# A change to a kernel

A Trainium2 kernel in Tile. Each change is traced through the code before it is run; then its result is given, and at the end why.

## The inputs

From the reference program:

~~~python
kernel_name = 'mk_gnn_preln_d1_gnn_r8_4a04e2'
_drawn_inputs = setup_inputs
def setup_inputs(seed: int=0):
    np.random.seed(seed)
    _w = jnp.asarray
    def _rec_inputs():
        import jax
        import jax.numpy as jnp
        _gk = jax.random.key(seed)
        x = -0.0003713 + 1 * jax.random.normal(jax.random.fold_in(_gk, 1), (12500, 128), jnp.float32)
        src = jax.random.randint(jax.random.fold_in(_gk, 2), (200000,), 0, 12500, jnp.int32)
        dst = jnp.minimum((12500 * jax.random.uniform(jax.random.fold_in(_gk, 3), (200000,)) ** 2.0).astype(jnp.int32), 99999)
        _o = jnp.argsort(dst, stable=True)
        src = src[_o]
        dst = dst[_o]
        edge_type_4 = jax.random.randint(jax.random.fold_in(_gk, 12), (200000,), 0, 4, jnp.int32)
        return (x, src, dst, edge_type_4)
    x, src, dst, edge_type_4 = _rec_inputs()
    def _L0_gnn_setup():
        import jax, jax.numpy as jnp
        import numpy as np
        N_NODES = 12500
        N_EDGES = 75000
        IN_FEATS = 128
        OUT_FEATS = 128
        N_ETYPES = 4
        key = jax.random.key(seed)
        k_x, k_ei, k_et, k_w, k_b = jax.random.split(key, 5)
        x = jax.random.normal(k_x, (N_NODES, IN_FEATS), dtype=jnp.float32)
        edge_index = jax.random.randint(k_ei, (2, N_EDGES), 0, N_NODES, dtype=jnp.int64)
        edge_types = jax.random.randint(k_et, (N_EDGES,), 0, N_ETYPES, dtype=jnp.int64)
        W = jax.random.normal(k_w, (N_ETYPES, IN_FEATS, OUT_FEATS), dtype=jnp.float32) * (1.0 / np.sqrt(IN_FEATS))
        b = jax.random.normal(k_b, (N_ETYPES, OUT_FEATS), dtype=jnp.float32) * 0.01
        return {'x': x, 'edge_index': edge_index, 'edge_types': edge_types, 'W': W, 'b': b}
    _L0_gnn_all = _L0_gnn_setup()
    _L0_gnn_in = {k: v for k, v in _L0_gnn_all.items() if k in ('W', 'b')}
    del _L0_gnn_all
    return {'x': x, 'src': src, 'dst': dst, 'edge_type_4': edge_type_4, 'L0_gnn_W': _L0_gnn_in['W'], 'L0_gnn_b': _L0_gnn_in['b']}
def setup_inputs(seed=0):
    import zlib
    import numpy as np
    out = dict(_drawn_inputs(seed))
    spreads = {}
    factors = {'L0_gnn_b': 2.754}
    for name, (base, spread) in spreads.items():
        noise = np.random.default_rng([zlib.crc32(name.encode()), seed]).standard_normal(out[name].shape)
        drawn = base * np.exp(spread * noise) if base else spread * noise
        out[name] = jnp.asarray(drawn.astype(out[name].dtype))
    for name, factor in factors.items():
        out[name] = (out[name] * factor).astype(out[name].dtype)
    return out
~~~

## The kernel

This version passes the check below. Parts that the changes do not touch are left out, as marked.

~~~python
from contextlib import ExitStack
import concourse.bass as bass
import concourse.tile as tile
from concourse import mybir
from concourse._compat import with_exitstack
from concourse.masks import make_identity
F32 = mybir.dt.float32
BF16 = mybir.dt.bfloat16
F16 = mybir.dt.float16
I32 = mybir.dt.int32
AF = mybir.ActivationFunctionType
ALU = mybir.AluOpType
AX = mybir.AxisListType
PSUM = bass.MemoryType.PSUM
DRAM = bass.MemoryType.DRAM
DVE = mybir.EngineType.DVE
P = 128
EPS = 1e-5
XG = 8
G = 16
SG = 4
WIN = 32
RAW = 8
ROOM = 12
DENSE = 3
VBMAX = 48
HB = 4
OB = 4
HG = 8
@with_exitstack
def kernel_body(
    ctx: ExitStack,
    tc: tile.TileContext,
# ... lines 34 to 40 left out
):
    nc = tc.nc
    N, D = x.shape
    E = src.shape[0]
    NT, _, DO = w.shape
    assert D == P and DO == P
    NW = -(-N // P)
    T = -(-E // P)
    TB = -(-T // P)
    NFULL = E // P
    REST = E - NFULL * P
    D3 = 3 * D
    N3 = 3 * NT
    NC = NW * P + WIN
    assert NT * WIN == P
    C0 = DENSE * P
    E0 = C0 * P
    TM = T - C0
    BM = TB - DENSE
    q = E0 / E
    ND = int(N * q**2 + 5 * 2 * q * N * (q * (1 - q) / E) ** 0.5) // 8 * 8 + 8
# ... lines 62 to 67 left out
    NS = starts_of[-1]
    def window_of(c):
        a_node = E * ((((c + G) * P / E) ** 2 + 1 / N) ** 0.5 - (c + G) * P / E)
        return next((n for n in (16, 24) if (n - 1) * a_node > P + 6 * P**0.5), WIN)
    virtual = [(k, d) for k in range(0, len(levels), 2) for d in range(levels[k])]
    VB = -(-len(virtual) // -(-len(virtual) // VBMAX))
    NB = NW * NT
    NL = N - (P - 1) * NW
    assert 0 < NL < NW
    def rows_of(j):
        return min(P, N - j * P)
    def load_nodes(t, j0, j1):
        n = j1 - j0
        if j1 <= NL:
            nc.sync.dma_start(t[:, :n, :], bass.AP(x.tensor, x.offset + j0 * D, [[NW * D, P], [D, n], [1, D]]))
        else:
            rows = x[: (P - 1) * NW, :].rearrange("(p j) d -> p j d", j=NW)
            nc.sync.dma_start(t[: P - 16, :n, :], rows[: P - 16, j0:j1, :])
            nc.sync.dma_start(t[P - 16 : P - 1, :n, :], rows[P - 16 :, j0:j1, :])
            nc.sync.dma_start(t[P - 1 :, :n, :], x[:n, :].rearrange("(p j) d -> p j d", p=1))
    def edge_rows(t, a, q0, q1, rest):
        nf = min(q1, NFULL // P)
        if nf < q1:
            nc.vector.memset(t[:, nf - q0, :], rest)
            nr = NFULL - nf * P
            if nr:
                nc.sync.dma_start(t[:nr, nf - q0, :], a[nf * P * P : NFULL * P].rearrange("(p e) -> p e", e=P))
            if REST:
                nc.sync.dma_start(
                    t[nr : nr + 1, nf - q0, :REST], a[NFULL * P :].rearrange("(p e) -> p e", p=1)
                )
        if nf > q0:
            nc.sync.dma_start(
                t[:, : nf - q0, :], a[q0 * P * P : nf * P * P].rearrange("(b p e) -> p b e", p=P, e=P)
            )
    const = ctx.enter_context(tc.tile_pool(name="const", bufs=1))
    dram = ctx.enter_context(tc.tile_pool(name="dram", bufs=1, space=DRAM))
    htab = dram.tile([P * NW, D3], BF16, name="htab")
    sums = dram.tile([NW * P + 2 * P, DO], F32, name="sums")
    srcT = const.tile([P, BM, P], I32, name="srcT")
    keyT = const.tile([P, BM, P], F32, name="keyT")
    brow = const.tile([1, TM], I32, name="brow")
    acc = const.tile([P, NC], F32, name="acc")
    wsb = const.tile([P, NT, DO], F32, name="wsb")
    b12 = const.tile([N3, DO], BF16, name="b12")
    flag = const.tile([P, 1], I32, name="flag")
    mid = ExitStack()
    hpool = mid.enter_context(tc.tile_pool(name="rows", bufs=5))
    opool = mid.enter_context(tc.tile_pool(name="onehots", bufs=2))
    spool = mid.enter_context(tc.tile_pool(name="typed", bufs=2))
    x_ps = mid.enter_context(tc.tile_pool(name="x_ps", bufs=3, space=PSUM))
    s_ps = mid.enter_context(tc.tile_pool(name="s_ps", bufs=3, space=PSUM))
    y_ps = mid.enter_context(tc.tile_pool(name="y_ps", bufs=1, space=PSUM))
    a_ps = mid.enter_context(tc.tile_pool(name="a_ps", bufs=1, space=PSUM))
    early = ExitStack()
    whats = ExitStack()
    wpool = whats.enter_context(tc.tile_pool(name="what", bufs=1))
    prep = early.enter_context(tc.tile_pool(name="prep", bufs=2))
    npool = early.enter_context(tc.tile_pool(name="nodes", bufs=2))
    ident = const.tile([P, P], F32, name="ident")
    make_identity(nc, ident)
    ends = const.tile([P, BM, 2], F32, name="ends")
    wide_from = [next((m for m in range(0, TM, G) if window_of(C0 + m) >= n), TM) for n in (24, 32)]
    row_i = const.tile([P, BM], I32, name="row_i")
    nc.gpsimd.iota(row_i, pattern=[[P, BM]], base=0, channel_multiplier=1)
    rowf = const.tile([P, BM], F32, name="rowf")
    nc.vector.tensor_copy(rowf, row_i)
    span = const.tile([P, BM], F32, name="span")
    more = const.tile([P, BM], F32, name="more")
    nc.vector.tensor_scalar(span, rowf, wide_from[0] - 0.5, 8.0, ALU.is_gt, ALU.mult)
    nc.vector.tensor_scalar(more, rowf, wide_from[1] - 0.5, 8.0, ALU.is_gt, ALU.mult)
    nc.vector.tensor_add(span, span, more)
    nc.vector.tensor_single_scalar(span, span, 16.0, op=ALU.add)
    QB = 4
    def prep_edges(q0, q1):
        n = q1 - q0
        m0, m1 = q0 - DENSE, q1 - DENSE
        si = prep.tile([P, QB, P], I32, name="si")
        edge_rows(si, src, q0, q1, 0)
        ty = prep.tile([P, QB, P], I32, name="ty")
        edge_rows(ty, etype, q0, q1, NT)
        di = prep.tile([P, QB, P], I32, name="di")
        edge_rows(di, dst, q0, q1, 0)
        if q1 * P > NFULL and REST:
            r = NFULL % P
            nc.sync.dma_start(
                di[r : r + 1, n - 1, REST:], dst[E - (P - REST) :].rearrange("(p e) -> p e", p=1)
            )
        sf = prep.tile([P, QB, P], F32, name="sf")
        nc.vector.tensor_copy(sf[:, :n], si[:, :n])
        pg = x_ps.tile([P, QB, P], F32, name="pt")
        for q in range(n):
            nc.tensor.transpose(pg[:, q, :], sf[:, q, :], ident)
        (nc.scalar.copy if m0 == 0 else nc.vector.tensor_copy)(srcT[:, m0:m1, :], pg[:, :n, :])
        first = prep.tile([P, QB], F32, name="first")
        nc.vector.tensor_copy(first[:, :n], di[:, :n, 0])
        rel = prep.tile([P, QB, P], F32, name="rel")
        for q in range(n):
            nc.vector.tensor_scalar(rel[:, q, :], di[:, q, :], first[:, q : q + 1], None, ALU.subtract)
        key = prep.tile([P, QB, P], F32, name="key")
        for q in range(n):
            nc.vector.scalar_tensor_tensor(
                key[:, q, :], ty[:, q, :], span[:, m0 + q : m0 + q + 1], rel[:, q, :], op0=ALU.mult, op1=ALU.add
            )
        pk = x_ps.tile([P, QB, P], F32, name="pt")
        for q in range(n):
            nc.tensor.transpose(pk[:, q, :], key[:, q, :], ident)
        nc.scalar.copy(keyT[:, m0:m1, :], pk[:, :n, :])
        nc.vector.tensor_reduce(ends[:, m0:m1, 0], rel[:, :n], AX.X, ALU.max)
        nc.vector.tensor_sub(ends[:, m0:m1, 0], ends[:, m0:m1, 0], span[:, m0:m1])
        nc.vector.tensor_reduce(ends[:, m0:m1, 1], rel[:, :n], AX.X, ALU.min)
    warm = const.tile([1, 1], F32, name="warm")
    nc.vector.memset(warm, 0.0)
    nc.scalar.copy(warm, warm)
    prep_edges(DENSE, DENSE + 1)
    first0 = const.tile([P, DENSE], F32, name="first0")
    what = wpool.tile([P, 4, DENSE, P], F16, name="what")
    def prep_dense():
        si = prep.tile([P, QB, P], I32, name="si")
        edge_rows(si, src, 0, DENSE, 0)
        ty = prep.tile([P, QB, P], I32, name="ty")
        edge_rows(ty, etype, 0, DENSE, 0)
        di = prep.tile([P, QB, P], I32, name="di")
        edge_rows(di, dst, 0, DENSE, 0)
        n = slice(0, DENSE)
        nc.vector.tensor_copy(first0, di[:, n, 0])
        nc.vector.tensor_scalar(what[:, 0], di[:, n], 1.0, 2047.0, ALU.add, ALU.min)
        lo = prep.tile([P, QB, P], I32, name="sf")
        nc.vector.tensor_single_scalar(lo[:, n], si[:, n], float(-(-(1 << 16) // NW)), op=ALU.mult)
        nc.vector.tensor_single_scalar(lo[:, n], lo[:, n], 16, op=ALU.arith_shift_right)
        bk = prep.tile([P, QB, P], F32, name="rel")
        nc.vector.scalar_tensor_tensor(bk[:, n], lo[:, n], float(-NW), si[:, n], op0=ALU.mult, op1=ALU.add)
        over = prep.tile([P, QB, P], F32, name="key")
        nc.vector.tensor_single_scalar(over[:, n], bk[:, n], -0.5, op=ALU.is_lt)
        nc.vector.tensor_sub(what[:, 1], lo[:, n], over[:, n])
        nc.vector.scalar_tensor_tensor(bk[:, n], over[:, n], float(NW), bk[:, n], op0=ALU.mult, op1=ALU.add)
        nc.vector.tensor_single_scalar(what[:, 3], ty[:, n], 1.0, op=ALU.add)
        nc.vector.scalar_tensor_tensor(what[:, 2], bk[:, n], float(NT), what[:, 3], op0=ALU.mult, op1=ALU.add)
    iota_i = const.tile([P, P], I32, name="iota_i")
    nc.gpsimd.iota(iota_i, pattern=[[1, P]], base=0, channel_multiplier=0)
    iota_b = const.tile([P, P], BF16, name="iota_b")
    nc.vector.tensor_copy(iota_b, iota_i)
    iota_f = const.tile([P, P], F32, name="iota_f")
    nc.vector.tensor_copy(iota_f, iota_i)
    iota_d = prep.tile([P, NB], I32, name="iota_d", bufs=1)
    nc.gpsimd.iota(iota_d, pattern=[[1, NB]], base=1, channel_multiplier=0)
    cidx_i = const.tile([P, DENSE], I32, name="cidx_i")
    nc.gpsimd.iota(cidx_i, pattern=[[P, DENSE]], base=0, channel_multiplier=1)
    cidx = const.tile([P, DENSE], F32, name="cidx")
    nc.vector.tensor_copy(cidx, cidx_i)
    iota_n = const.tile([P, NB], F16, name="iota_n")
    nc.vector.tensor_copy(iota_n, iota_d)
    ones_h = const.tile([P, P], F16, name="ones_h")
    nc.vector.memset(ones_h, 1.0)
    ones_b = const.tile([P, 3], BF16, name="ones_b")
    nc.vector.memset(ones_b, 1.0)
    ones = const.tile([P, P], F32, name="ones")
    nc.vector.memset(ones, 1.0)
    eps = const.tile([P, 1], F32, name="eps")
    nc.vector.memset(eps, EPS)
    pick = const.tile([P, NT, N3], BF16, name="pick")
# ... lines 229 to 231 left out
            nc.vector.memset(pick[:, t, c * NT + t : c * NT + t + 1], 1.0)
    pick_f = const.tile([P, NT, N3], F32, name="pick_f")
    nc.vector.tensor_copy(pick_f, pick)
    def normalize(xt, h, n, r, what):
        mv = what.tile([P, G, 2], F32, name="mv")
        rstd = what.tile([P, G], F32, name="rstd")
        nmr = what.tile([P, G], F32, name="nmr")
        for k in range(n):
            st = what.tile([P, 6], F32, name="st")
            nc.vector.bn_stats(st[:r], xt(k))
            nc.vector.bn_aggr(mv[:r, k, :], st[:r])
        nc.scalar.activation(rstd[:r, :n], mv[:r, :n, 1], AF.Sqrt, bias=eps[:r], scale=1.0)
        nc.vector.reciprocal(rstd[:r, :n], rstd[:r, :n])
        nc.vector.scalar_tensor_tensor(
            nmr[:r, :n], mv[:r, :n, 0], -1.0, rstd[:r, :n], op0=ALU.mult, op1=ALU.mult
        )
        for k in range(n):
            nc.scalar.activation(h(k), xt(k), AF.Relu, bias=nmr[:r, k : k + 1], scale=rstd[:r, k : k + 1])
    def table(j0, j1, r):
        n = j1 - j0
        xt = npool.tile([P, XG, D], F32, name="xt")
        load_nodes(xt, j0, j1)
        h = npool.tile([P, XG, D], F32, name="h")
        h3 = npool.tile([P, XG, 3, D], BF16, name="h3")
        normalize(lambda k: xt[:r, k, :], lambda k: h[:r, k, :], n, r, npool)
        nc.scalar.copy(h3[:r, :n, 0, :], h[:r, :n, :])
        nc.vector.tensor_sub(h[:r, :n, :], h[:r, :n, :], h3[:r, :n, 0, :])
        nc.scalar.copy(h3[:r, :n, 1, :], h[:r, :n, :])
        nc.vector.tensor_sub(h3[:r, :n, 2, :], h[:r, :n, :], h3[:r, :n, 1, :])
        nc.sync.dma_start(
            htab.rearrange("(p j) f -> p j f", j=NW)[:, j0:j1, :], h3[:, :n].rearrange("p j c d -> p j (c d)")
        )
    tables = []
    for j0, j1 in ((0, NL), (NL, NW)):
        for j in range(j0, j1, XG):
            tables.append((j, min(j + XG, j1), P))
    srcf = srcT.rearrange("p b e -> p (b e)")
    keyf = keyT.rearrange("p b e -> p (b e)")
    def gather(t0, g, table, width):
        got = []
        for h0 in range(0, g, HG):
            hm = hpool.tile([P, HG * D3], BF16, name="hm")
            rows = hm if table is htab else hm.bitcast(F32)
            for i in range(h0, min(h0 + HG, g)):
                nc.gpsimd.indirect_dma_start(
                    out=rows[:, (i - h0) * width : (i - h0 + 1) * width],
                    out_offset=None,
                    in_=table,
                    in_offset=bass.IndirectOffsetOnAxis(ap=srcf[:, t0 + i : t0 + i + 1], axis=0),
                )
            got.append(rows)
        return lambda i, c, n: got[i // HG][:, (i % HG * n + c) * D : (i % HG * n + c + 1) * D]
    def sum_up(t0, g, rows, raw):
        win = window_of(C0 + t0)
        K = NT * win
        if raw:
            oh = npool.tile([P, G, P], F32, name="ohf")[:, :, :K]
            normalize(lambda k: rows(k, 0, 1), lambda k: rows(k, 0, 1), g, P, npool)
        else:
            oh = opool.tile([P, G, P], BF16, name="oh")[:, :, :K]
        for i in range(g):
            nc.vector.tensor_scalar(
                oh[:, i, :], (iota_f if raw else iota_b)[:, :K], keyf[:, t0 + i : t0 + i + 1], None, ALU.is_equal
            )
        sb = spool.tile([P, G * P], F32, name="sb")[:, : G * K].rearrange("p (g t n) -> p g t n", g=G, t=NT)
        nparts = 1 if raw else 3
        for i0 in range(0, g, SG):
            i1 = min(i0 + SG, g)
            ps = s_ps.tile([P, SG, P], F32, name="ps")[:, :, :K]
            for i in range(i0, i1):
                for c in range(nparts):
                    nc.tensor.matmul(
                        ps[:, i - i0, :],
                        rows(i, c, nparts),
                        oh[:, i, :],
                        start=(c == 0),
                        stop=(c == nparts - 1),
                    )
            nc.scalar.copy(sb[:, i0:i1].rearrange("p g t n -> p g (t n)"), ps[:, : i1 - i0, :])
            yield i1 / g
        ohv = oh.rearrange("p g (t n) -> p g t n", t=NT)
        pc = s_ps.tile([N3, G * WIN], F32, name="ps")[:, : G * win].rearrange("p (g n) -> p g n", g=G)
        for t in range(NT):
            nc.tensor.matmul(
                pc[:, :g, :], (pick_f if raw else pick)[:, t, :], ohv[:, :g, t, :], start=(t == 0), stop=(t == NT - 1)
            )
        cnt = spool.tile([N3, G * WIN], BF16, name="cnt")[:, : G * win].rearrange("p (g n) -> p g n", g=G)
        nc.scalar.copy(cnt[:, :g], pc[:, :g])
        py = y_ps.tile([P, G * WIN], F32, name="py")[:, : G * win].rearrange("p (g n) -> p g n", g=G)
        nc.tensor.matmul(py[:, :g, :], b12, cnt[:, :g, :], start=True, stop=False)
        for t in range(NT):
            nc.tensor.matmul(py[:, :g, :], wsb[:, t, :], sb[:, :g, t, :], start=False, stop=(t == NT - 1))
        _, at = nc.values_load_multi_w_load_instructions(
            brow[0:1, t0 : t0 + g],
            engines=[DVE],
            min_val=0,
            max_val=NC - WIN,
            skip_runtime_bounds_check_because="the row is clamped to this range on the chip",
        )
        for i in range(g):
            to = acc[:, bass.ds(at[i], win)]
            nc.vector.tensor_tensor(to, to, py[:, i, :], ALU.add)
    def put_out(j0, j1):
        nf = min(j1, N // P) - j0
        xt = outp.tile([P, XG, D], F32, name="xo")
        o = xt
        if nf:
            nc.sync.dma_start(xt[:, :nf, :], x[j0 * P : (j0 + nf) * P, :].rearrange("(j p) d -> p j d", p=P))
        if j0 + nf < j1:
            r = rows_of(j1 - 1)
            nc.sync.dma_start(xt[:r, nf, :], x[(j1 - 1) * P :, :])
        for q0 in range(j0, j1, SG):
            q1 = min(q0 + SG, j1)
            pt = x_ps.tile([P, SG, DO], F32, name="pt")
            for j in range(q0, q1):
                r = rows_of(j)
                nc.tensor.transpose(pt[:r, j - q0, :], acc[:, j * P : j * P + r], ident)
            for r, a0, a1 in ((P, q0, min(q1, j0 + nf)), (rows_of(j1 - 1), max(q0, j0 + nf), q1)):
                if a1 > a0:
                    nc.vector.tensor_add(
                        o[:r, a0 - j0 : a1 - j0, :], pt[:r, a0 - q0 : a1 - q0, :], xt[:r, a0 - j0 : a1 - j0, :]
                    )
        if nf:
            nc.sync.dma_start(out[j0 * P : (j0 + nf) * P, :].rearrange("(j p) d -> p j d", p=P), o[:, :nf, :])
        if j0 + nf < j1:
            nc.sync.dma_start(out[(j1 - 1) * P :, :], o[: rows_of(j1 - 1), nf, :])
    flushes = []
    for j0 in range(0, NW, XG):
        for ja, jb in ((j0, min(j0 + XG, NW)),) if j0 + XG < NW - XG else ((j0, j0 + XG // 2), (j0 + XG // 2, j0 + XG)):
            jb = min(jb, NW)
            if jb > ja:
                flushes.append((ja, jb, T * (min(jb * P, N) / N) ** 0.5 + ROOM - C0))
    sizes = [G] * (TM // G)
    r = TM % G
    sizes += [r - r // 3, r // 3] if r > 3 else [r] if r else []
    starts = [sum(sizes[:i]) for i in range(len(sizes))]
    plan = []
    for t0, g in zip(starts, sizes):
        for ja, jb, c in flushes:
            if t0 < c <= t0 + g < TM:
                plan.append((t0 + g, jb * P))
    bounds = list(plan)
    def check_all():
        bad = const.tile([P, 2], F32, name="bad")
        hi = const.tile([P, 2], F32, name="hi")
        nc.vector.tensor_reduce(hi[:, 0:1], ends[:, :, 0], AX.X, ALU.max)
        nc.vector.tensor_reduce(hi[:, 1:2], ends[:, :, 1], AX.X, ALU.min)
        nc.vector.tensor_single_scalar(bad[:, 0:1], hi[:, 0:1], -0.5, op=ALU.is_gt)
        nc.vector.tensor_single_scalar(bad[:, 1:2], hi[:, 1:2], -0.5, op=ALU.is_lt)
        low = const.tile([1, len(bounds)], F32, name="low")
        for k, (c, n) in enumerate(bounds):
            nc.vector.tensor_reduce(low[:, k : k + 1], brow[0:1, c:TM], AX.X, ALU.min)
            nc.vector.tensor_single_scalar(low[:, k : k + 1], low[:, k : k + 1], n - 0.5, op=ALU.is_lt)
        many = const.tile([P, 2], F32, name="many")
        nc.vector.tensor_reduce(many[:, 0:1], bad, AX.X, ALU.add)
        late = const.tile([1, 1], F32, name="late")
        nc.vector.tensor_reduce(late, low, AX.X, ALU.add)
        nc.vector.tensor_add(many[0:1, 0:1], many[0:1, 0:1], late)
        twice = const.tile([P, 1], F32, name="twice")
        nc.vector.tensor_single_scalar(twice, seen[:, 1:2], 1.5, op=ALU.is_gt)
        nc.vector.tensor_add(many[:, 0:1], many[:, 0:1], twice)
        nc.vector.tensor_copy(many[:, 1:2], seen[:, 0:1])
        pb = x_ps.tile([P, 2], F32, name="pt")
        nc.tensor.matmul(pb, ones, many, start=True, stop=True)
        sums_ok = const.tile([P, 2], F32, name="sums_ok")
        nc.vector.tensor_single_scalar(sums_ok[:, 0:1], pb[:, 0:1], 0.5, op=ALU.is_gt)
        nc.vector.tensor_single_scalar(sums_ok[:, 1:2], pb[:, 1:2], float(E0), op=ALU.not_equal)
        nc.vector.tensor_reduce(flag, sums_ok, AX.X, ALU.max)
    def make_slots():
        nc.vector.memset(seen, 0.0)
        with tc.tile_pool(name="dix", bufs=1) as dix:
            dcol = dix.tile([P, ND], F32, name="dcol")
            for a in range(0, ND, NB):
                z = min(a + NB, ND)
                nc.vector.tensor_single_scalar(dcol[:, a:z], iota_n[:, : z - a], a - 1.0, op=ALU.add)
            at = dix.tile([P, ND], F32, name="at")
            nth = dix.tile([P, ND], F32, name="nth")
            for a in range(0, ND, 512):
                z = min(a + 512, ND)
                pq = x_ps.tile([P, 512], F32, name="pt")
                for j in range(DENSE):
                    below = dix.tile([P, 512], F16, name="below", bufs=2)
# ... lines 414 to 427 left out
            qa = dix.tile([P, NS], F32, name="qa")
            d1 = dix.tile([P, NS], F32, name="d1")
# ... lines 430 to 434 left out
            tyT = dix.tile([P, NS], F32, name="tyT")
            both = dix.tile([P, 512], F32, name="both")
            def pick_out(q, a, z):
                n = z - a
                sels = []
                for j in range(DENSE):
                    sel = dix.tile([P, 512], F16, name="sel", bufs=DENSE)
# ... lines 442 to 445 left out
                for v in range(4):
                    pv = x_ps.tile([P, 512], F32, name="pt")
# ... lines 448 to 451 left out
                    if v == 0:
                        mask = dix.tile([P, 512], F32, name="mask", bufs=2)
# ... lines 454 to 478 left out
            bf3 = dix.tile([3, NT, DO], F32, name="bf3")
            nc.sync.dma_start(bf3.rearrange("p t o -> p (t o)"), b.rearrange("t o -> (t o)").partition_broadcast(3))
            bs3 = dix.tile([3, NT, DO], F32, name="bs3")
            for c in range(3):
                bh3 = dix.tile([3, NT, DO], BF16, name="bh3")
# ... lines 484 to 490 left out
            b3 = dix.tile([3, NT, DO], BF16, name="b3")
            nc.vector.tensor_copy(b3, bs3)
            cnt3 = dix.tile([3, NT, NS], BF16, name="cnt3")
            for a in range(0, NS, 512):
                z = min(a + 512, NS)
                for t in range(NT):
                    is_t = dix.tile([P, 512], BF16, name="is_t", bufs=2)
                    nc.vector.tensor_single_scalar(is_t[:, : z - a], tyT[:, a:z], t + 1.0, op=ALU.is_equal)
                    pn = x_ps.tile([3, 512], F32, name="pt")
                    nc.tensor.matmul(pn[:, : z - a], ones_b, is_t[:, : z - a], start=True, stop=True)
                    nc.scalar.copy(cnt3[:, t, a:z], pn[:, : z - a])
            for a in range(0, ND, 512):
                z = min(a + 512, ND)
                pn = x_ps.tile([P, 512], F32, name="pt")
# ... lines 505 to 515 left out
    def dense_work():
        for v0 in range(0, len(virtual), VB):
            vs = virtual[v0 : v0 + VB]
            nv = len(vs)
            counts = dense.tile([P, NW, VB * NT], BF16, name="counts")
            todo = []
            for i, (k, d) in enumerate(vs):
                todo.append((i, starts_of[k] + d, True, not (k + 1 < len(levels) and d < levels[k + 1])))
                if not todo[-1][3]:
                    todo.append((i, starts_of[k + 1] + d, False, True))
            for s0 in range(0, len(todo), OB):
                part = todo[s0 : s0 + OB]
                o1 = ohp.tile([P, OB, P], BF16, name="o1")
                o2 = ohp.tile([P, OB, NB], BF16, name="o2")
                for k, (i, s, first, last) in enumerate(part):
                    nc.vector.tensor_scalar(o1[:, k, :], iota_b, loT[:, s : s + 1], None, ALU.is_equal)
                    nc.vector.tensor_scalar(o2[:, k, :], iota_n, hkT[:, s : s + 1], None, ALU.is_equal)
                for k, (i, s, first, last) in enumerate(part):
                    if first:
                        pb = x_ps.tile([P, NB], F32, name="pt")
                    nc.tensor.matmul(pb, o1[:, k, :], o2[:, k, :], start=first, stop=last)
                    if last:
                        nc.scalar.copy(
                            counts[:, :, i * NT : (i + 1) * NT], pb.rearrange("p (b t) -> p b t", t=NT)
                        )
                    yield 0.25
            pa = a_ps.tile([P, VB * NT], F32, name="pa")
            for j0 in range(0, NW, HB):
                j1 = min(j0 + HB, NW)
                hs = hsp.tile([P, HB, D3], BF16, name="hs")
                nc.sync.dma_start(
                    hs[:, : j1 - j0, :], htab.rearrange("(p j) f -> p j f", j=NW)[:, j0:j1, :]
                )
                for j in range(j0, j1):
                    r = P
                    for c in range(3):
                        nc.tensor.matmul(
                            pa[:, : nv * NT],
                            hs[:r, j - j0, c * D : (c + 1) * D],
                            counts[:r, j, : nv * NT],
                            start=(j == 0 and c == 0),
                            stop=(j == NW - 1 and c == 2),
                        )
                yield 0.33 * (j1 - j0)
            sd = hsp.tile([P, VB, NT], F32, name="sd")
            nc.scalar.copy(sd[:, :nv].rearrange("p v t -> p (v t)"), pa[:, : nv * NT])
            py = y_ps.tile([P, VB], F32, name="py")
            for t in range(NT):
                nc.tensor.matmul(py[:, :nv], wsb[:, t, :], sd[:, :nv, t], start=(t == 0), stop=(t == NT - 1))
            i = 0
            while i < nv:
                k, d = vs[i]
                n = min(nv - i, levels[k] - d)
                nc.vector.tensor_tensor(acc[:, d : d + n], acc[:, d : d + n], py[:, i : i + n], ALU.add)
                i += n
    seen = const.tile([P, 2], F32, name="seen")
    one = const.tile([P, 1], F32, name="one")
    work = None
    spent = 0.0
    for gi, (t0, g) in enumerate(zip(starts, sizes)):
        raw = gi < RAW
        if gi == 0:
            rows = gather(t0, g, x, D)
            for a in tables[:1]:
                table(*a)
            w3 = w.rearrange("t i o -> i t o")
            nc.sync.dma_start(wsb, w3)
            bf = prep.tile([N3, DO], F32, name="bf")
            for c in range(3):
                nc.sync.dma_start(bf[c * NT : (c + 1) * NT, :], b)
            with nc.allow_non_contiguous_dma(reason="one element per chunk"):
                nc.sync.dma_start(
                    brow[0:1, : NFULL - C0],
                    dst[E0 : NFULL * P].rearrange("(q c e) -> q c e", q=1, e=P)[:, :, 0],
                )
                if REST:
                    nc.sync.dma_start(
                        brow[0:1, NFULL - C0 :], dst[NFULL * P : NFULL * P + 1].rearrange("(q c) -> q c", q=1)
                    )
            for k in range(0, NC, NC // 8):
                nc.vector.memset(acc[:, k : min(k + NC // 8, NC)], 0.0)
            nc.vector.tensor_scalar(brow, brow, 0.0, float(NC - WIN), ALU.max, ALU.min)
            part12 = prep.tile([N3, 3], F32, name="part12")
            nc.vector.tensor_reduce(
                part12, ident[:N3, :N3].rearrange("p (c t) -> p c t", c=3), AX.X, ALU.add
            )
            bs = prep.tile([N3, DO], F32, name="bs")
            for c in range(3):
                bh = prep.tile([N3, DO], BF16, name="bh")
                nc.vector.tensor_copy(bh, bf)
                if c == 0:
                    nc.vector.tensor_scalar(bs, bh, part12[:, 0:1], None, ALU.mult)
                else:
                    nc.vector.scalar_tensor_tensor(bs, bh, part12[:, c : c + 1], bs, op0=ALU.mult, op1=ALU.add)
                if c < 2:
                    nc.vector.tensor_sub(bf, bf, bh)
            nc.vector.tensor_copy(b12, bs)
            for a in tables[1:2]:
                table(*a)
            done = 2
        elif raw:
            rows = gather(t0, g, x, D)
            for a in tables[done : done + 2]:
                table(*a)
            done += 2
            if gi == 1:
                prep_dense()
            elif DENSE + 1 + (gi - 2) * QB < TB:
                prep_edges(DENSE + 1 + (gi - 2) * QB, min(DENSE + 1 + (gi - 1) * QB, TB))
        else:
            rows = gather(t0, g, htab, D3)
        if gi == RAW - 1:
            assert done >= len(tables)
        for part in sum_up(t0, g, rows, raw):
            while work and spent < share * (gi - RAW + part):
                cost = next(work, None)
                if cost is None:
                    work = None
                else:
                    spent += cost
        if gi == RAW - 1:
            early.close()
            slots = mid.enter_context(tc.tile_pool(name="slots", bufs=1, side="right"))
            loT = slots.tile([P, NS], F32, name="loT")
            hkT = slots.tile([P, NS], F32, name="hkT")
            make_slots()
            whats.close()
            outp = mid.enter_context(tc.tile_pool(name="outp", bufs=2))
            dense = mid.enter_context(tc.tile_pool(name="dense", bufs=1))
            ohp = mid.enter_context(tc.tile_pool(name="ohp", bufs=2))
            hsp = mid.enter_context(tc.tile_pool(name="hsp", bufs=5))
            work = dense_work()
            total = 0.25 * NS + 0.33 * NW * -(-len(virtual) // VB)
            share = total / (len(sizes) - RAW - 6)
        ready = [f for f in flushes if gi >= RAW and t0 + g >= f[2] and t0 + g < TM and not (work and f[0] * P < ND)]
        for f in ready:
            flushes.remove(f)
            ja, jb, _ = f
            put_out(ja, jb)
            assert any(c <= t0 + g and n == jb * P for c, n in bounds)
        if gi == len(sizes) - 6:
            check_all()
    for ja, jb, _ in flushes:
        put_out(ja, jb)
    mid.close()
    rv = nc.values_load(flag[0:1, 0:1], min_val=0, max_val=1)
    with tc.If(rv > 0):
        with tc.tile_pool(name="slow", bufs=1) as slow, tc.tile_pool(name="slow_ps", bufs=1, space=PSUM) as slow_ps:
            zero = slow.tile([P, DO], F32, name="zero")
            nc.vector.memset(zero, 0.0)
            for j in range(NW + 2):
                nc.sync.dma_start(sums[j * P : (j + 1) * P, :], zero)
            bsb = slow.tile([P, NT, DO], F32, name="bsb")
            nc.sync.dma_start(bsb.rearrange("p t o -> p (t o)"), b.rearrange("t o -> (t o)").partition_broadcast(P))
            part_i = slow.tile([P, 1], I32, name="part_i")
            nc.gpsimd.iota(part_i, pattern=[[0, 1]], base=NW * P + P, channel_multiplier=1)
            part_f = slow.tile([P, 1], F32, name="part_f")
            nc.vector.tensor_copy(part_f, part_i)
            before = slow.tile([P, P], F32, name="before")
# ... lines 675 to 677 left out
            srcS = slow.tile([P, TB, P], F32, name="srcS")
            dstT = slow.tile([P, TB, P], F32, name="dstT")
            typT = slow.tile([P, TB, P], F32, name="typT")
            for of, to, rest in ((src, srcS, 0), (dst, dstT, 0), (etype, typT, NT)):
                for q in range(TB):
                    ei = slow.tile([P, 1, P], I32, name="ei")
                    edge_rows(ei, of, q, q + 1, rest)
                    ef = slow.tile([P, P], F32, name="ef")
                    nc.vector.tensor_copy(ef, ei[:, 0, :])
                    pq = slow_ps.tile([P, P], F32, name="pd")
# ... lines 688 to 692 left out
            with tc.For_i(0, T, 1) as t:
                d1 = slow.tile([P, 1], F32, name="d1")
                nc.vector.tensor_copy(d1, dstf[:, bass.ds(t, 1)])
                g1 = slow.tile([P, 1], I32, name="g1")
                nc.vector.tensor_copy(g1, srcs[:, bass.ds(t, 1)])
                tf = slow.tile([P, 1], F32, name="tf")
                nc.vector.tensor_copy(tf, typf[:, bass.ds(t, 1)])
                h3 = slow.tile([P, D3], BF16, name="h3")
# ... lines 701 to 703 left out
                hh = slow.tile([P, D], F32, name="hh")
                nc.vector.tensor_add(hh, h3[:, 2 * D :], h3[:, D : 2 * D])
                nc.vector.tensor_add(hh, hh, h3[:, :D])
                pd = slow_ps.tile([P, P], F32, name="pd")
                nc.tensor.transpose(pd, hh, ident)
                ht = slow.tile([P, P], F32, name="ht")
                nc.vector.tensor_copy(ht, pd)
                pm = slow_ps.tile([P, NT * DO], F32, name="pm")
                nc.tensor.matmul(pm, ht, wsb.rearrange("i t o -> i (t o)"), start=True, stop=True)
                yt = slow.tile([P, NT, DO], F32, name="yt")
                nc.vector.tensor_tensor(yt.rearrange("p t o -> p (t o)"), pm, bsb.rearrange("p t o -> p (t o)"), ALU.add)
                mm = slow.tile([P, DO], F32, name="mm")
                nc.vector.memset(mm, 0.0)
                for k in range(NT):
                    is_k = slow.tile([P, 1], F32, name="is_k")
                    nc.vector.tensor_single_scalar(is_k, tf, float(k), op=ALU.is_equal)
                    nc.vector.scalar_tensor_tensor(mm, yt[:, k, :], is_k, mm, op0=ALU.mult, op1=ALU.add)
                row = slow.tile([P, 1], I32, name="row")
                nc.vector.tensor_copy(row, d1)
                got = slow.tile([P, DO], F32, name="got")
# ... lines 724 to 726 left out
                pe = slow_ps.tile([P, P], F32, name="pd")
                nc.tensor.transpose(pe, d1.to_broadcast([P, P]), ident)
                eq = slow.tile([P, P], F32, name="eq")
                nc.vector.tensor_scalar(eq, pe, d1, None, ALU.is_equal)
                later = slow.tile([P, P], F32, name="later")
                nc.vector.tensor_mul(later, eq, before)
                nl = slow.tile([P, 1], F32, name="nl")
                nc.vector.tensor_reduce(nl, later, AX.X, ALU.add)
                nc.vector.tensor_single_scalar(nl, nl, 0.5, op=ALU.is_gt)
                spare = slow.tile([P, 1], F32, name="spare")
                nc.vector.tensor_sub(spare, part_f, d1)
                to_f = slow.tile([P, 1], F32, name="to_f")
                nc.vector.scalar_tensor_tensor(to_f, spare, nl, d1, op0=ALU.mult, op1=ALU.add)
                to = slow.tile([P, 1], I32, name="to")
                nc.vector.tensor_copy(to, to_f)
                pa = slow_ps.tile([P, DO], F32, name="pa")
# ... lines 743 to 747 left out
            for j in range(NW):
                r = rows_of(j)
                so = slow.tile([P, DO], F32, name="so")
                nc.sync.dma_start(so[:r], sums[j * P : j * P + r, :])
                xo = slow.tile([P, D], F32, name="xo")
# ... lines 753 to 755 left out
_INS = ["x", "src", "dst", "edge_type_4", "L0_gnn_W", "L0_gnn_b"]
def kernel(**inputs):
# ... lines 758 to 762 left out
    for name in _INS:
        a = _np.ascontiguousarray(inputs[name])
        arrays[f"in_{name}_dram"] = a
        args.append(
            nc.dram_tensor(f"in_{name}_dram", a.shape, mybir.dt.from_np(a.dtype), kind="ExternalInput").ap()
        )
    shape = inputs["x"].shape
    args.append(nc.dram_tensor("out_0_dram", shape, F32, kind="ExternalOutput").ap())
# ... lines 771 to 775 left out
~~~

## The check

Each version is built for the chip and then run in the instruction-level simulator with its race detector on. The run must end, and the outputs must be finite and agree with the reference within bounds. A version can fail by a data race, a semaphore race, a deadlock, NaN or inf, wrong values, a read of memory that it has not written, or a refusal by the build. The simulator fills memory that was never written with NaN and refuses most reads of bytes that still belong to an earlier tile. Tile gives a tile its slot at its first write; tiles of one tag take their slots in the order in which the code first writes them, while other ready work may be reordered; a deadlock over slots is found when the kernel is built.

## Change 1, to the kernel above

~~~diff
--- before.py
+++ after.py
@@ -122,8 +122,9 @@
     early = ExitStack()
     whats = ExitStack()
     wpool = whats.enter_context(tc.tile_pool(name="what", bufs=1))
-    prep = early.enter_context(tc.tile_pool(name="prep", bufs=2))
+    prep = early.enter_context(tc.tile_pool(name="prep", bufs=1))
     npool = early.enter_context(tc.tile_pool(name="nodes", bufs=2))
+    aheads = early.enter_context(tc.tile_pool(name="aheads", bufs=4))
     ident = const.tile([P, P], F32, name="ident")
     make_identity(nc, ident)
     ends = const.tile([P, BM, 2], F32, name="ends")
@@ -138,8 +139,8 @@
     nc.vector.tensor_scalar(more, rowf, wide_from[1] - 0.5, 8.0, ALU.is_gt, ALU.mult)
     nc.vector.tensor_add(span, span, more)
     nc.vector.tensor_single_scalar(span, span, 16.0, op=ALU.add)
-    QB = 4
-    def prep_edges(q0, q1):
+    QB = max(2, DENSE)
+    def prep_edges(q0, q1, prep, QB):
         n = q1 - q0
         m0, m1 = q0 - DENSE, q1 - DENSE
         si = prep.tile([P, QB, P], I32, name="si")
@@ -158,7 +159,7 @@
         pg = x_ps.tile([P, QB, P], F32, name="pt")
         for q in range(n):
             nc.tensor.transpose(pg[:, q, :], sf[:, q, :], ident)
-        (nc.scalar.copy if m0 == 0 else nc.vector.tensor_copy)(srcT[:, m0:m1, :], pg[:, :n, :])
+        nc.scalar.copy(srcT[:, m0:m1, :], pg[:, :n, :])
         first = prep.tile([P, QB], F32, name="first")
         nc.vector.tensor_copy(first[:, :n], di[:, :n, 0])
         rel = prep.tile([P, QB, P], F32, name="rel")
@@ -176,10 +177,10 @@
         nc.vector.tensor_reduce(ends[:, m0:m1, 0], rel[:, :n], AX.X, ALU.max)
         nc.vector.tensor_sub(ends[:, m0:m1, 0], ends[:, m0:m1, 0], span[:, m0:m1])
         nc.vector.tensor_reduce(ends[:, m0:m1, 1], rel[:, :n], AX.X, ALU.min)
-    warm = const.tile([1, 1], F32, name="warm")
+    warm = const.tile([P, 1], F32, name="warm")
     nc.vector.memset(warm, 0.0)
     nc.scalar.copy(warm, warm)
-    prep_edges(DENSE, DENSE + 1)
+    prep_edges(DENSE, DENSE + 1, prep, QB)
     first0 = const.tile([P, DENSE], F32, name="first0")
     what = wpool.tile([P, 4, DENSE, P], F16, name="what")
     def prep_dense():
@@ -232,12 +233,12 @@
             nc.vector.memset(pick[:, t, c * NT + t : c * NT + t + 1], 1.0)
     pick_f = const.tile([P, NT, N3], F32, name="pick_f")
     nc.vector.tensor_copy(pick_f, pick)
-    def normalize(xt, h, n, r, what):
-        mv = what.tile([P, G, 2], F32, name="mv")
-        rstd = what.tile([P, G], F32, name="rstd")
-        nmr = what.tile([P, G], F32, name="nmr")
+    def stats(xt, n, r, what, tag):
+        mv = what.tile([P, XG, 2], F32, name="mv" + tag)
+        rstd = what.tile([P, XG], F32, name="rstd" + tag)
+        nmr = what.tile([P, XG], F32, name="nmr" + tag)
         for k in range(n):
-            st = what.tile([P, 6], F32, name="st")
+            st = what.tile([P, 6], F32, name="st", bufs=4)
             nc.vector.bn_stats(st[:r], xt(k))
             nc.vector.bn_aggr(mv[:r, k, :], st[:r])
         nc.scalar.activation(rstd[:r, :n], mv[:r, :n, 1], AF.Sqrt, bias=eps[:r], scale=1.0)
@@ -245,15 +246,22 @@
         nc.vector.scalar_tensor_tensor(
             nmr[:r, :n], mv[:r, :n, 0], -1.0, rstd[:r, :n], op0=ALU.mult, op1=ALU.mult
         )
+        return rstd, nmr
+    def normalize(xt, h, n, r, of):
+        rstd, nmr = of
         for k in range(n):
             nc.scalar.activation(h(k), xt(k), AF.Relu, bias=nmr[:r, k : k + 1], scale=rstd[:r, k : k + 1])
+    seen_x = {}
+    def look(j0, j1, r):
+        xt = npool.tile([P, XG, D], F32, name="xt", bufs=4)
+        load_nodes(xt, j0, j1)
+        seen_x[j0] = xt, stats(lambda k: xt[:r, k, :], j1 - j0, r, aheads, "t")
     def table(j0, j1, r):
         n = j1 - j0
-        xt = npool.tile([P, XG, D], F32, name="xt")
-        load_nodes(xt, j0, j1)
+        xt, of = seen_x.pop(j0)
         h = npool.tile([P, XG, D], F32, name="h")
         h3 = npool.tile([P, XG, 3, D], BF16, name="h3")
-        normalize(lambda k: xt[:r, k, :], lambda k: h[:r, k, :], n, r, npool)
+        normalize(lambda k: xt[:r, k, :], lambda k: h[:r, k, :], n, r, of)
         nc.scalar.copy(h3[:r, :n, 0, :], h[:r, :n, :])
         nc.vector.tensor_sub(h[:r, :n, :], h[:r, :n, :], h3[:r, :n, 0, :])
         nc.scalar.copy(h3[:r, :n, 1, :], h[:r, :n, :])
@@ -281,18 +289,22 @@
                 )
             got.append(rows)
         return lambda i, c, n: got[i // HG][:, (i % HG * n + c) * D : (i % HG * n + c + 1) * D]
-    def sum_up(t0, g, rows, raw):
+    def sum_up(t0, g, rows, raw, last):
         win = window_of(C0 + t0)
         K = NT * win
         if raw:
             oh = npool.tile([P, G, P], F32, name="ohf")[:, :, :K]
-            normalize(lambda k: rows(k, 0, 1), lambda k: rows(k, 0, 1), g, P, npool)
         else:
             oh = opool.tile([P, G, P], BF16, name="oh")[:, :, :K]
         for i in range(g):
             nc.vector.tensor_scalar(
                 oh[:, i, :], (iota_f if raw else iota_b)[:, :K], keyf[:, t0 + i : t0 + i + 1], None, ALU.is_equal
             )
+        if raw:
+            for h0 in range(0, g, HG):
+                row = lambda k: rows(h0 + k, 0, 1)
+                n = min(HG, g - h0)
+                normalize(row, row, n, P, stats(row, n, P, npool, ""))
         sb = spool.tile([P, G * P], F32, name="sb")[:, : G * K].rearrange("p (g t n) -> p g t n", g=G, t=NT)
         nparts = 1 if raw else 3
         for i0 in range(0, g, SG):
@@ -317,7 +329,7 @@
             )
         cnt = spool.tile([N3, G * WIN], BF16, name="cnt")[:, : G * win].rearrange("p (g n) -> p g n", g=G)
         nc.scalar.copy(cnt[:, :g], pc[:, :g])
-        py = y_ps.tile([P, G * WIN], F32, name="py")[:, : G * win].rearrange("p (g n) -> p g n", g=G)
+        py = (x_ps.tile([P, G * WIN], F32, name="pt") if last else y_ps.tile([P, G * WIN], F32, name="py"))[:, : G * win].rearrange("p (g n) -> p g n", g=G)
         nc.tensor.matmul(py[:, :g, :], b12, cnt[:, :g, :], start=True, stop=False)
         for t in range(NT):
             nc.tensor.matmul(py[:, :g, :], wsb[:, t, :], sb[:, :g, t, :], start=False, stop=(t == NT - 1))
@@ -357,13 +369,14 @@
             nc.sync.dma_start(out[(j1 - 1) * P :, :], o[: rows_of(j1 - 1), nf, :])
     flushes = []
     for j0 in range(0, NW, XG):
-        for ja, jb in ((j0, min(j0 + XG, NW)),) if j0 + XG < NW - XG else ((j0, j0 + XG // 2), (j0 + XG // 2, j0 + XG)):
-            jb = min(jb, NW)
-            if jb > ja:
-                flushes.append((ja, jb, T * (min(jb * P, N) / N) ** 0.5 + ROOM - C0))
-    sizes = [G] * (TM // G)
-    r = TM % G
-    sizes += [r - r // 3, r // 3] if r > 3 else [r] if r else []
+        step = XG if j0 + XG < NW - XG else 2
+        for ja in range(j0, min(j0 + XG, NW), step):
+            jb = min(ja + step, NW)
+            flushes.append((ja, jb, T * (min(jb * P, N) / N) ** 0.5 + ROOM - C0))
+    ends_in = [12, 8, 4, 3]
+    FULL = (TM - sum(ends_in)) // G
+    r = TM - sum(ends_in) - FULL * G
+    sizes = [G] * FULL + ([r] if r else []) + ends_in
     starts = [sum(sizes[:i]) for i in range(len(sizes))]
     plan = []
     for t0, g in zip(starts, sizes):
@@ -576,8 +589,8 @@
         raw = gi < RAW
         if gi == 0:
             rows = gather(t0, g, x, D)
-            for a in tables[:1]:
-                table(*a)
+            for a in tables[:2]:
+                look(*a)
             w3 = w.rearrange("t i o -> i t o")
             nc.sync.dma_start(wsb, w3)
             bf = prep.tile([N3, DO], F32, name="bf")
@@ -593,7 +606,8 @@
                         brow[0:1, NFULL - C0 :], dst[NFULL * P : NFULL * P + 1].rearrange("(q c) -> q c", q=1)
                     )
             for k in range(0, NC, NC // 8):
-                nc.vector.memset(acc[:, k : min(k + NC // 8, NC)], 0.0)
+                n = min(k + NC // 8, NC) - k
+                nc.scalar.copy(acc[:, k : k + n], warm.to_broadcast([P, n]))
             nc.vector.tensor_scalar(brow, brow, 0.0, float(NC - WIN), ALU.max, ALU.min)
             part12 = prep.tile([N3, 3], F32, name="part12")
             nc.vector.tensor_reduce(
@@ -610,23 +624,30 @@
                 if c < 2:
                     nc.vector.tensor_sub(bf, bf, bh)
             nc.vector.tensor_copy(b12, bs)
-            for a in tables[1:2]:
+            for a in tables[:2]:
                 table(*a)
+            for a in tables[2:4]:
+                look(*a)
             done = 2
         elif raw:
             rows = gather(t0, g, x, D)
             for a in tables[done : done + 2]:
                 table(*a)
+            for a in tables[done + 2 : done + 4]:
+                look(*a)
             done += 2
             if gi == 1:
                 prep_dense()
-            elif DENSE + 1 + (gi - 2) * QB < TB:
-                prep_edges(DENSE + 1 + (gi - 2) * QB, min(DENSE + 1 + (gi - 1) * QB, TB))
+            elif gi == 3:
+                prep_edges(DENSE + 1, DENSE + 3, prep, QB)
         else:
             rows = gather(t0, g, htab, D3)
+            q = (t0 + 4 * G) // P
+            if (t0 + 4 * G) % P < G and DENSE + 3 <= DENSE + q < TB:
+                prep_edges(DENSE + q, DENSE + q + 1, later, 1)
         if gi == RAW - 1:
             assert done >= len(tables)
-        for part in sum_up(t0, g, rows, raw):
+        for part in sum_up(t0, g, rows, raw, gi >= FULL):
             while work and spent < share * (gi - RAW + part):
                 cost = next(work, None)
                 if cost is None:
@@ -641,19 +662,20 @@
             make_slots()
             whats.close()
             outp = mid.enter_context(tc.tile_pool(name="outp", bufs=2))
+            later = mid.enter_context(tc.tile_pool(name="later", bufs=1))
             dense = mid.enter_context(tc.tile_pool(name="dense", bufs=1))
             ohp = mid.enter_context(tc.tile_pool(name="ohp", bufs=2))
             hsp = mid.enter_context(tc.tile_pool(name="hsp", bufs=5))
             work = dense_work()
             total = 0.25 * NS + 0.33 * NW * -(-len(virtual) // VB)
-            share = total / (len(sizes) - RAW - 6)
+            share = total / (FULL - RAW - 2)
         ready = [f for f in flushes if gi >= RAW and t0 + g >= f[2] and t0 + g < TM and not (work and f[0] * P < ND)]
         for f in ready:
             flushes.remove(f)
             ja, jb, _ = f
             put_out(ja, jb)
             assert any(c <= t0 + g and n == jb * P for c, n in bounds)
-        if gi == len(sizes) - 6:
+        if gi == FULL - 8:
             check_all()
     for ja, jb, _ in flushes:
         put_out(ja, jb)
~~~

### Trace

1. Hunks in order.
- `prep` goes to bufs=1; new pool `aheads`, bufs=4.
- `QB` = max(2, 3) = 3; `prep_edges` takes pool and QB.
- The `srcT` copy out of PSUM `pg` is always on ScalarE.
- `warm` becomes [P,1].
- `normalize` is split into `stats` (tiles XG wide, `st` bufs=4) and `normalize`; `look` loads `xt` (bufs=4) and writes stats into `aheads`; `table` pops them.
- `sum_up`: raw rows are normalized in halves of HG; `py` comes from `x_ps` tag "pt" when `last`.
- Flush step 2 at the tail; `sizes` ends in [r, 12, 8, 4, 3].
- `acc` is zeroed by ScalarE from broadcast `warm`.
- look/table pipeline; `prep_edges` at gi == 3 and in non-raw groups from pool `later`.
- `share` and the place of `check_all` move.

2. Numbers. N=12500, E=200000, NW=98, T=1563, TB=13, NFULL=1562, REST=64, C0=384, TM=1179, BM=10, NL=54. sum(ends_in)=27, FULL=1152//16=72, r=0. `sizes` is 72×16 then 12, 8, 4, 3; tail starts are 1152, 1164, 1172, 1176 and end at 1179. No r group exists.

3. Is every block of `srcT`, `keyT`, `ends` written before it is read? Block m holds columns 128m..128m+127. Block 0 is written before the loop. Blocks 1 and 2 are written at gi=3 with n=2 ≤ QB=3; block 1 is first read at gi=8 (t0=128). In the non-raw branch the test is (t0+64)%128 < 16 and 6 ≤ 3+q < 13. At gi=12, t0=192, q=2: 5 < 6, skipped, already done. At gi=20, t0=320, q=3: block 3, first read at gi=24. Then gi=28, 36, 44, 52, 60 give q=4..8, and gi=68 (t0=1088) gives q=9, global block 12, the partial one; there `q1 * P > NFULL` holds with n-1=0. Tail groups: 1216%128=64, 1228%128=76, 84, 88, no further call. Gathers and one-hots are covered four groups ahead. `later` is created at gi=7, before its first use at gi=20.

4. When does `check_all` read `ends`? It is traced at gi == FULL-8 = 64. Its first lines are `tensor_reduce(hi[:, 0:1], ends[:, :, 0], AX.X, ALU.max)` and `tensor_reduce(hi[:, 1:2], ends[:, :, 1], AX.X, ALU.min)`, over all BM=10 blocks. By gi=64 the calls have written m=0..8 (the last at gi=60). `ends[:, 9:10, :]` is written only by the `prep_edges(12, 13, later, 1)` call at gi=68. No printed line memsets `ends`; it is `const.tile([P, BM, 2], F32, name="ends")`, written solely in `prep_edges`. In the passing version all blocks were done by gi=4. Dependencies follow trace order, so the gi=68 write is ordered after this read, not before it. The read therefore takes 8 bytes per partition, bytes 72..79 of `ends`, that nothing has written, on every schedule.

5. What does that read meet? `const` is the first pool opened and stays alive, so no earlier tile of a closed pool is shown to have held those bytes; they are never-written memory, filled with NaN by the simulator. If the read itself is refused, the run ends there. If it is served, NaN enters the max and min reductions. Either `hi` becomes NaN and `is_gt`/`is_lt` yield 0, or the reduction drops it; the Trainium skill does not say which. In both cases `bad` is finite and `flag` is not raised by this term, so no NaN reaches `out`. The fault is a read of unwritten memory, with NaN as operand on the way.

6. The other inputs of `check_all`. `brow` is loaded in full at gi=0; `seen` is written in `make_slots` at gi=7, whose deciding lines are left out. `bounds` needs a group end with t0 < c ≤ t0+g < TM; the assert after `put_out` is met by the group whose end first reaches f[2], since ends are increasing. `brow[0:1, c:TM]` is non-empty as c < TM. This closes.

7. Can bufs=1 in `prep` deadlock? Within `prep_edges` each tag has one tile. In `prep_dense` the tags si, ty, di, sf, rel, key are each used once. `bh` is allocated three times: each is read by the `bs` update and `tensor_sub(bf, bf, bh)` before the next `tensor_copy(bh, bf)`, so one slot is free in time. No cycle.

8. The look/table pipeline. `tables` has 7 + 6 = 13 entries. gi=0: look 0,1; table 0,1; look 2,3. gi=1: table 2,3; look 4,5. gi=5: table 10,11; look 12. gi=6: table 12; `done` reaches 16 ≥ 13 at gi=7. Every `pop` finds its key. At most four `xt` and four stats sets are live, and each look follows the tables that free earlier slots. `st` is tagged separately in `aheads` and `npool`. n ≤ XG=8 fits `mv`; raw halves have n=8=HG. The lambda `row` is consumed inside its own trip of h0, so late binding does no harm.

9. Zeroing `acc`. NC=12576, NC//8=1572, eight copies cover it exactly. `warm` is memset to 0.0 on all P partitions, then read with a zero step from SBUF by ScalarE; a step of 0 on a free dim stays within the partition. The dynamic VectorE adds to `acc` come later in trace order and Tile orders them.

10. `py` under tag "pt". [P, 512] F32 is 2 KiB, one bank, the tag's existing size (`pq` is [P,512]). For gi=72..75 `py` is read by the adds in the same `sum_up`; `put_out` tiles come after, with three slots. `work` is drained earlier: share = total/62 is reached near gi=70. PSUM stays at 3+3+1+1 banks. `pg` at QB=1 is smaller.

11. Space. `xt` grows by 2×4 KiB; `prep` falls from six tags × 2 × 2 KiB = 24 KiB to 6 × 1.5 = 9 KiB; the early phase shrinks. `later` adds six × 512 B plus `first`, about 3 KiB, in the late phase. NS and VB depend on lines left out, so the total cannot be formed.

12. Windows. `window_of(C0 + t0)` must equal `span` per column. Thresholds `wide_from` are multiples of G; tail starts 1164, 1172, 1176 lie after 1152, and a_node there is about 8.1 at c+G≈1552: 23×8.1=186 < 195.9, so win=32 throughout the tail, in agreement with `span`. The flush at gi≈70 for low nodes follows the end of `work`.

13. Weighing. The one fault certain on every schedule is `check_all` at gi=64 reading `ends[:, 9, :]`, written only at gi=68. A build refusal for the 3 KiB pool is possible but unsupported by a sum. A pass remains possible if the NaN is absorbed by the comparisons unreported, and a NaN report is the other form it may take. The forecast is a read of never-written memory.

Verdict before the run: it reads memory that it has not written, or goes out of bounds (chance of passing: 24 in 100).

### Result

The version read memory that it had not written, or went out of bounds.

~~~text
RuntimeError: Attempt to read data for sbuf tensor ends_107 (id: 14) accessed memory that's partially uninitialized
~~~

## Trying a fix

Step 4 found it: `ends_107` is `ends`, and its unwritten part is block 9, which the check at gi 64 reads before the write at gi 68. A repair must trace `check_all` after that write; `FULL - 4` is the first such place.

~~~diff
--- before.py
+++ after.py
@@ -676,5 +676,5 @@
             put_out(ja, jb)
             assert any(c <= t0 + g and n == jb * P for c, n in bounds)
-        if gi == FULL - 8:
+        if gi == FULL - 4:
             check_all()
     for ja, jb, _ in flushes:
~~~

FULL - 4 is 68. In that iteration `prep_edges(12, 13, later, 1)` comes before `sum_up`, and `check_all` after both, so all ten blocks of `ends` are written and Tile orders the reductions behind them. No tile is added; `pb` only takes its turn on tag "pt" later. The remaining risk is a fault in the tail groups or in the final values that the early stop hid; it seems small. Chance of passing: 88 in 100.

The patched version passed the check.

The run confirms that the read of `ends` was the fault and that no second one hid behind it, for the check's inputs in the simulator; the patched version was not run on a chip. The patch cures the fault: the reductions now come after block 9's write. It keeps all else the change set out to do and gives up four trips between `check_all` and the end. A later trip such as `FULL - 1` would also follow that write.

## Why change 1 failed

A reader of a whole tile is safe only if every block's write is traced before it: Tile orders accesses as the code gives them and does not move a later write in front of an earlier read. The order comes from the code; the rule that such a read stops the run comes from the message. In the original kernel the same reduce was safe because every block was prepared by gi=4.

On a chip (not run) stale bytes would stand in for block 9: the window guard for the last 27 chunks is lost, or `flag` triggers the slow path needlessly, so harm depends on the inputs.

The trace in hindsight. Step 4 decided it, and the pass of the patched version bears it out.

The message settles the doubt of steps 5 and 13: the read is refused outright, so what NaN does in the reductions never arises. Step 5's finite `bad` was a guess about NaN comparisons. The run also shows that the build found room for `later`, which step 11 left open.

For step 6, the `nc.vector.memset(seen, 0.0)` that writes all of `seen` is printed; only the lines of `make_slots` that set its later values are left out.

To carry over. When a change spreads the producers of a tile over later loop trips, list the trip of the last block's write and compare it with every reader that spans the whole tile, such as a one-off check, not only with the per-block readers.
